# A change to a kernel

A Trainium2 kernel in Tile. Each change is traced through the code before it is run; then its result is given, and at the end why.

## The inputs

From the reference program:

~~~python
kernel_name = 'mk_flamingo_gated_d1_seqx_r4_635fb9'
~~~

The reference program's inputs, by name, type and shape:

~~~text
x: float32 [32, 128, 512]
ctx_512: float32 [32, 128, 128]
g_xattn: float32 [1]
g_ffn: float32 [1]
L0_xattn_Wq: float32 [2048, 512]
L0_xattn_w_kc_q: float32 [16, 128, 384]
L0_xattn_w_kc_kv: float32 [16, 128, 128]
L0_xattn_W_qr: float32 [16, 384, 64]
L0_xattn_W_kr: float32 [16, 128, 64]
L0_xattn_Wo: float32 [512, 2048]
L0_ffn_router: float32 [512, 8]
L0_ffn_w_up_gate: float32 [8, 512, 704]
L0_ffn_w_down: float32 [8, 352, 512]
L0_ffn_shared_w_up_gate: float32 [512, 2816]
L0_ffn_shared_w_down: float32 [1408, 512]
~~~

## The kernel

This version passes the check below. Parts that the changes do not touch are left out, as marked.

~~~python
from contextlib import ExitStack
import concourse.bass as bass
import concourse.tile as tile
from concourse import mybir
from concourse.bass import ts
from concourse.masks import make_identity
from concourse._compat import with_exitstack
F32 = mybir.dt.float32
FR = mybir.dt.float32r
I32 = mybir.dt.int32
U32 = mybir.dt.uint32
U16 = mybir.dt.uint16
AF = mybir.ActivationFunctionType
ALU = mybir.AluOpType
AX = mybir.AxisListType
PSUM = bass.MemoryType.PSUM
DRAM = bass.MemoryType.DRAM
P = 128
B, S, D = 32, 128, 512
T = B * S
H, K, DC, DCQ, R = 16, 128, 128, 384, 64
E, TOPK, I, J = 8, 2, 352, 1408
CAP = (T * TOPK * 5 + E * 4 - 1) // (E * 4)
EPS = 1e-5
ND = D // P
GB = 2
GT = GB * S
NG = B // GB
NT = T // P
RT = 4
NWARM = 12
NIT = 4
NCT = CAP // P
HP = 4
NJ = J // P
NQA = 3 * (K + R) + D
SG = 4
ST = SG * P
ICH = [(0, 128), (128, 128), (256, 96)]
CGS = [(0, 4), (4, 4), (8, 2)]
# ... lines 41 to 60 left out
):
    nc = tc.nc
    XH, XL, PSA = nc.vector, nc.gpsimd, 1
    LN_ENG, PLO_ENG = nc.vector, (nc.gpsimd, nc.gpsimd)
    PIN0, PIN1, PINS = 3, 31, [nc.tensor.engine, nc.scalar.engine, nc.vector.engine]
    NPF = 3
    NXG, NPL, NXF = 4, 2, 2
    mm = nc.tensor.matmul
    def f32(ap):
        return ap.bitcast(F32)
    def split(hi, lo, src, hi_eng=None, lo_eng=None):
        he = hi_eng or nc.scalar
        if he is nc.scalar:
            nc.scalar.copy(hi, src)
        else:
            he.tensor_copy(hi, src)
        (lo_eng or nc.vector).tensor_tensor(lo, src, f32(hi), ALU.subtract)
    def planes(out, src, eng):
        (eng.copy if eng is nc.scalar else eng.tensor_copy)(out, src.bitcast(U16).rearrange("p (d t) -> p t d", t=2))
    def join(out, pl):
        nc.vector.tensor_copy(
            out.bitcast(U16).rearrange("p c (s t) -> p c s t", t=2), pl.rearrange("p (t c) s -> p c s t", t=2)
        )
    def mm3(ps, w, x, start, stop):
        (wh, wl), (xh, xl) = w, x
        mm(ps, wh, xh, start=start, stop=False)
        mm(ps, wh, xl, start=False, stop=False)
        mm(ps, wl, xh, start=False, stop=stop)
    dram = ctx.enter_context(tc.tile_pool(name="dram", bufs=1, space=DRAM))
    x1_d = dram.tile([T, D], F32, name="x1_d")
    xn_d = dram.tile([T, 2 * D], U16, name="xn_d")
    xnT_d = dram.tile([P, ND, T], F32, name="xnT_d")
    NSLOT = E * CAP
    NIDS = NSLOT + T * TOPK
    ids_d = [dram.tile([NIDS, 1], I32, name=f"ids_d{i}") for i in range(NIT)]
    eo_d = dram.tile([NSLOT, D], F32, name="eo_d")
    const = ctx.enter_context(tc.tile_pool(name="const", bufs=1))
    ident = const.tile([P, P], F32, name="ident")
    make_identity(nc, ident)
    ones = const.tile([P, P], F32, name="ones")
    nc.gpsimd.memset(ones, 1.0)
    upper = const.tile([P, P], F32, name="upper")
    nc.gpsimd.memset(upper, 1.0)
    nc.gpsimd.affine_select(
        out=upper, in_=upper, pattern=[[1, P]], compare_op=ALU.is_gt, fill=0.0, base=0, channel_multiplier=-1
    )
    nhalf = const.tile([P, 1], F32, name="nhalf")
    nc.gpsimd.memset(nhalf, -0.5)
    iota_e = const.tile([P, E], F32, name="iota_e")
    tok_id = const.tile([P, NT], I32, name="tok_id")
    dump_id = const.tile([P, NT * TOPK], F32, name="dump_id")
    iota_ei = const.tile([P, E], I32, name="iota_ei")
    nc.gpsimd.iota(iota_ei, pattern=[[1, E]], base=0, channel_multiplier=0)
    nc.vector.tensor_copy(iota_e, iota_ei)
    nc.gpsimd.iota(tok_id, pattern=[[P, NT]], base=0, channel_multiplier=1)
    dump_i = const.tile([P, NT * TOPK], I32, name="dump_i")
    nc.gpsimd.iota(dump_i, pattern=[[1, NT * TOPK]], base=NSLOT, channel_multiplier=NT * TOPK)
    nc.vector.tensor_copy(dump_id, dump_i)
    dump_v = dump_id.rearrange("p (t k) -> p t k", k=TOPK)
    tg_x = const.tile([P, 1], F32, name="tg_x")
    tg_f = const.tile([P, 1], F32, name="tg_f")
    wt_all = const.tile([P, NT, TOPK], F32, name="wt_all")
    ids_in = const.tile([P, NIT, E, NCT], I32, name="ids_in")
    ids = const.tile([P, E, NCT], I32, name="ids")
    gidx_all = const.tile([P, NT, TOPK], I32, name="gidx_all")
    def load_shared(m, raw, up, dn):
        for gu in range(2):
            r = raw(gu)
            v = r.rearrange("p (c m) -> p c m", c=ND)
            nc.sync.dma_start(
                out=v, in_=s_up_gate[:, gu * J + m * P : gu * J + (m + 1) * P].rearrange("(c p) m -> p c m", p=P)
            )
            split(up[0][:, :, gu, :], up[1][:, :, gu, :], v)
        r = raw(2)
        nc.sync.dma_start(out=r, in_=s_down[ts(m, P), :])
        split(dn[0], dn[1], r)
        return up, dn
    with ExitStack() as c1:
        ac = c1.enter_context(tc.tile_pool(name="ac", bufs=1))
        ones_r = ac.tile([P, P], FR, name="ones_r")
        nc.vector.tensor_copy(ones_r, ones)
        upper_r = ac.tile([P, P], FR, name="upper_r")
        nc.vector.tensor_copy(upper_r, upper)
        cos_sb = ac.tile([P, DC], F32, name="cos_sb")
        sin_sb = ac.tile([P, DC], F32, name="sin_sb")
        router_s = ac.tile([P, ND, P], FR, name="router_s")
        fold = ac.tile([2 * E, E], F32, name="fold")
        nc.vector.tensor_tensor(fold, ident[: 2 * E, :E], ident[: 2 * E, E : 2 * E], ALU.add)
        qw = tc.tile_pool(name="qw", bufs=1, side="right")
        qwp = qw.__enter__()
        weff = [qwp.tile([P, ND, H * R], FR, name=f"weff{i}") for i in range(2)]
        wkr_s = [qwp.tile([P, H, R], FR, name=f"wkr{i}") for i in range(2)]
        vw = c1.enter_context(tc.tile_pool(name="vw", bufs=2, reuse_waits="tile"))
        wvo = {}
        xp = c1.enter_context(tc.tile_pool(name="xp", bufs=2, reuse_waits="tile"))
        lnp = c1.enter_context(tc.tile_pool(name="lnp", bufs=5, reuse_waits="tile"))
        smp = c1.enter_context(tc.tile_pool(name="smp", bufs=3, reuse_waits="tile"))
        ps_a = c1.enter_context(tc.tile_pool(name="ps_a", bufs=PSA, space=PSUM))
        ps_b = c1.enter_context(tc.tile_pool(name="ps_b", bufs=8-2*PSA, space=PSUM))
        def pair(pool, shape, tag, name, **kw):
            return [pool.tile(shape, FR, tag=f"{tag}{i}", name=f"{name}_{i}", **kw) for i in range(2)]
        def layernorm(src, name):
            st = smp.tile([P, nc.vector.BN_STATS_DIM], F32, tag="bst", name=f"bst_{name}")
            nc.vector.bn_stats(st, src)
            mv = smp.tile([P, nc.vector.BN_AGGR_DIM], F32, tag="bmv", name=f"bmv_{name}")
            nc.vector.bn_aggr(mv, st)
            ve = smp.tile([P, 1], F32, tag="ve", name=f"ve_{name}")
            nc.vector.tensor_scalar(ve, mv[:, 1:2], EPS, None, ALU.add)
            rstd = smp.tile([P, 1], F32, tag="rstd", name=f"rstd_{name}")
            nc.gpsimd.tensor_tensor(rstd, ve, nhalf, ALU.pow)
            def rest():
                xn = lnp.tile([P, D], F32, tag="xn", name=f"xn_{name}")
                nc.vector.tensor_scalar(xn, src, mv[:, 0:1], rstd, ALU.subtract, ALU.mult)
                return xn
            return rest
        def to_planes(xn, name):
            pl = lnp.tile([P, 2 * D], U16, tag="xn", name=f"pl_{name}")
            planes(pl.rearrange("p (t d) -> p t d", t=2), xn, LN_ENG)
            return pl
        def dma_transpose(pl, name):
            plT = lnp.tile([P, 2 * ND, P], U16, tag="xn", name=f"plT_{name}")
            nc.sync.dma_start(out=plT, in_=pl, transpose=True)
            return plT
        staged = {}
        def stage_q(hp):
            st = vw.tile([P, 2 * HP * D], F32, tag=f"wvo{hp % 2}", name=f"stq_{hp}")
            v = st[:, : 2 * NQA].rearrange("p (h f) -> p h f", h=2)
            nc.sync.dma_start(out=v, in_=wqa[hp])
            staged[hp] = [(v[:, hh, : 3 * (K + R)], v[:, hh, 3 * (K + R) :]) for hh in range(2)]
        def prepare_q(hp):
            pw = ps_b.tile([P, ND, 2, R], F32, tag="psb", name=f"pw_{hp}")
            pa = ps_b.tile([P, 2, R], F32, tag="psb", name=f"pa_{hp}")
            for hh, (ab, _) in enumerate(staged[hp]):
                for c in range(3):
                    mm(pa[:, hh, :], ab[:, ts(c, K)], ab[:, 3 * K + c * R : 3 * K + (c + 1) * R], start=(c == 0), stop=(c == 2))
            a_sb = smp.tile([P, 2, R], F32, tag="a_sb", name=f"a_{hp}", bufs=2)
            nc.vector.tensor_copy(a_sb, pa)
            for hh, (_, w) in enumerate(staged.pop(hp)):
                for dc in range(ND):
                    mm(pw[:, dc, hh, :], w[:, ts(dc, P)], a_sb[:, hh, :], start=True, stop=True)
            pv = pw.rearrange("p c h r -> p c (h r)")
            split(weff[0][:, :, ts(hp, 2 * R)], weff[1][:, :, ts(hp, 2 * R)], pv, nc.vector)
        def wvo_tiles(hf):
            return [vw.tile([P, 2 * HP, D], FR, tag=f"wvo{i}", name=f"wvo{hf}_{i}") for i in range(2)]
        def stage_vo(h):
            hf, n = divmod(h, 2 * HP)
            if n == 0:
                st = xp.tile([P, 2 * HP, DC], F32, tag="xin", name=f"stkv_{hf}", bufs=3)
                nc.sync.dma_start(out=st, in_=wkckv[h : h + 2 * HP].rearrange("h k d -> k h d"))
                staged["kv", hf] = st
            wo = lnp.tile([P, D], F32, tag="xn", name=f"sto_{h}")
            nc.sync.dma_start(out=wo, in_=wo_t[ts(h, K), :])
            staged["wo", h] = wo
        def prepare_vo(h):
            hf, n = divmod(h, 2 * HP)
            if n == 0 and hf == 1:
                wvo[1] = wvo_tiles(1)
            if ("wo", h) not in staged:
                stage_vo(h)
            kckv = staged["kv", hf][:, n, :]
            wo = staged.pop(("wo", h))
            pv = ps_b.tile([P, D], F32, tag="psb", name=f"pv_{h}")
            mm(pv, kckv, wo, start=True, stop=True)
            split(wvo[hf][0][:, n, :], wvo[hf][1][:, n, :], pv, nc.vector)
        groups = {}
        def load_group(g):
            xin = xp.tile([P, GB, D], F32, tag="xin", name=f"xin_{g}", bufs=3)
            nc.sync.dma_start(out=xin, in_=x[GB * g : GB * (g + 1)].rearrange("b s d -> s b d"))
            kv = xp.tile([P, GB, DC], F32, tag="kv", name=f"kv_{g}", bufs=1)
            nc.sync.dma_start(out=kv, in_=kvc[GB * g : GB * (g + 1)].rearrange("b l d -> l b d"))
            groups[g] = dict(xin=xin, kv=kv)
        def rope_group(g):
            st = groups[g]
            kv = st["kv"]
            kr = xp.tile([P, GB, DC], F32, tag="kr", name=f"kr_{g}", bufs=1)
            rot = xp.tile([P, GB, DC], F32, tag="rot", name=f"rot_{g}", bufs=1)
            hd = DC // 2
            bc = lambda a: a.unsqueeze(1).to_broadcast([P, GB, a.shape[-1]])
            nc.gpsimd.tensor_tensor(rot[:, :, :hd], kv[:, :, hd:], bc(sin_sb[:, :hd]), ALU.mult)
            nc.gpsimd.tensor_tensor(rot[:, :, hd:], kv[:, :, :hd], bc(sin_sb[:, hd:]), ALU.mult)
            nc.gpsimd.tensor_tensor(kr, kv, bc(cos_sb), ALU.mult)
            nc.gpsimd.tensor_tensor(kr, kr, rot, ALU.add)
            st["kr"] = kr
            krs = pair(xp, [P, GB, DC], "krs", f"krs_{g}", bufs=2)
            split(krs[0], krs[1], kr, nc.gpsimd, nc.gpsimd)
            st["krs"] = krs
        def norm_group(g):
            st = groups[g]
            st["ln"] = [layernorm(st["xin"][:, b, :], f"a{g}_{b}") for b in range(GB)]
        def norm_group_rest(g):
            st = groups[g]
            st["xn"] = []
            for b, rest in enumerate(st["ln"]):
                xn = rest()
                st["xn"].append(xn if g == 0 else dma_transpose(to_planes(xn, f"a{g}_{b}"), f"a{g}_{b}"))
        def transpose_group(g):
            st = groups[g]
            xT = pair(xp, [P, ND, GT], "xT", f"xT_{g}", bufs=1)
            if g > 0:
                xfs = [lnp.tile([P, ND, P], F32, tag="pf", name=f"xf_{g}_{b}", bufs=NPF) for b in range(GB)]
                for xf, pl in zip(xfs, st["xn"]):
                    join(xf, pl)
                for b, xf in enumerate(xfs):
                    split(xT[0][:, :, ts(b, P)], xT[1][:, :, ts(b, P)], xf, XH, XL)
            for d2 in range(ND // 2) if g == 0 else ():
                pt = ps_b.tile([P, 2, GT], F32, tag="psb", name=f"ptx_{g}_{d2}")
                for c in range(2):
                    for b in range(GB):
                        nc.tensor.transpose(pt[:, c, ts(b, P)], st["xn"][b][:, ts(2 * d2 + c, P)], ident)
                split(xT[0][:, ts(d2, 2), :], xT[1][:, ts(d2, 2), :], pt)
            st["xT"] = xT
        def transpose_rope(g):
            st = groups[g]
            pk = ps_b.tile([P, GT], F32, tag="psb", name=f"pk_{g}")
            for b in range(GB):
                nc.tensor.transpose(pk[:, ts(b, P)], st["kr"][:, b, :], ident)
            krT = pair(xp, [P, GT], "krT", f"krT_{g}", bufs=1)
            split(krT[0], krT[1], pk)
            st["krT"] = krT
        def project(g, hf, j2):
            st = groups[g]
            if j2 == 0:
                st["qk", hf] = [xp.tile([P, HP, GT], F32, tag=t, name=f"{t}_{g}_{hf}", bufs=1) for t in ("qT", "kT")]
            qT, kT = st["qk", hf]
            xT, krT = st["xT"], st["krT"]
            pq = ps_b.tile([P, 2, GT], F32, tag="psb", name=f"pq_{g}_{hf}_{j2}")
            for c in range(2):
# ... lines 288 to 294 left out
            pk = ps_b.tile([P, 2, GT], F32, tag="psb", name=f"pkr_{g}_{hf}_{j2}")
# ... lines 296 to 303 left out
        def scores(u):
# ... lines 305 to 307 left out
            psc = ps_a.tile([P, 2, HP * S], F32, tag="psa", name=f"psc_{n}")
# ... lines 309 to 313 left out
            nmx = smp.tile([P, 2 * HP], F32, tag="mx", name=f"mx_{n}")
            nc.vector.tensor_reduce(nmx, psv, AX.X, ALU.max, negate=True)
            p = xp.tile([P, 2 * HP, S], F32, tag="p", name=f"p_{n}", bufs=1)
            sm = smp.tile([P, 2 * HP], F32, tag="sm", name=f"sm_{n}")
# ... lines 318 to 322 left out
        def normalize(u):
# ... lines 324 to 326 left out
            rs = smp.tile([P, 2 * HP], F32, tag="rs", name=f"rs_{n}")
            nc.vector.reciprocal(rs, sm)
            bc = lambda a: a.unsqueeze(2).to_broadcast([P, 2 * HP, S])
            (nc.gpsimd if g == 0 and hf == 0 else nc.vector).tensor_tensor(p, p, bc(rs), ALU.mult)
            probs[u] = []
            for par in range(2):
                pl = lnp.tile([P, 2, HP * S], U16, tag="ppl", name=f"ppl_{n}_{par}", bufs=2)
                planes(pl, p[:, ts(par, HP), :].rearrange("p h s -> p (h s)"), nc.scalar)
                t = lnp.tile([P, 2 * HP, S], U16, tag="pplT", name=f"pplT_{n}_{par}", bufs=2)
                nc.sync.dma_start(out=t, in_=pl.rearrange("p t d -> p (t d)"), transpose=True)
                probs[u].append(t)
        def transpose_probs(u):
            pts = []
            pfs = [lnp.tile([P, HP, S], F32, tag="pf", name=f"pf_{u}_{par}", bufs=NPF) for par in range(2)]
            for pf, pl in zip(pfs, probs.pop(u)):
                join(pf, pl)
            for par, pf in enumerate(pfs):
                pT = pair(smp, [P, HP * S], "pT", f"pT_{u}_{par}", bufs=2)
                split(pT[0], pT[1], pf.rearrange("p h s -> p (h s)"), nc.scalar, PLO_ENG[par])
                pts.append(pT)
            probs[u, "T"] = pts
        def contexts(u):
            g, hf, b = u
            krs = [t[:, b, :] for t in groups[g]["krs"]]
            cTs = []
            for par, pT in enumerate(probs.pop((u, "T"))):
                pc = ps_b.tile([P, HP * S], F32, tag="psb", name=f"pc_{u}_{par}")
                mm3(pc, krs, pT, start=True, stop=True)
                cT = pair(smp, [P, HP * S], "cT", f"cT_{u}_{par}", bufs=2)
                split(cT[0], cT[1], pc)
                cTs.append(cT)
            ctxs[u] = cTs
        def outputs(u):
            g, hf, b = u
            cTs = ctxs.pop(u)
            po = ps_b.tile([P, D], F32, tag="psb", name=f"po_{u}")
            for n in range(2 * HP):
                par, j = divmod(n, HP)
                h = 2 * (hf * HP + j) + par
                mm3(po, [t[:, ts(j, S)] for t in cTs[par]], [w[:, h % (2 * HP), :] for w in wvo[hf]], start=(n == 0), stop=(n == 2 * HP - 1))
            ctxs[u] = po
        def add_outputs(u):
            g, hf, b = u
            xb = groups[g]["xin"][:, b, :]
            nc.vector.scalar_tensor_tensor(xb, ctxs.pop(u), tg_x, xb, ALU.mult, ALU.add)
            if hf == 1:
                t = g * GB + b
                nc.sync.dma_start(out=x1_d[ts(t, P), :], in_=xb)
                xn2[t] = layernorm(xb, f"f{t}")
        def norm2(t):
            pl = to_planes(xn2.pop(t)(), f"f{t}")
            nc.sync.dma_start(out=xn_d[ts(t, P), :], in_=pl)
            xn2[t] = dma_transpose(pl, f"f{t}")
        lgs, lgTs, xn2, xnTs = {}, [], {}, {}
        rgroups = [(t, min(4, NT - 4 - t)) for t in range(0, NT - 4, 4)] + [(NT - 4, 2), (NT - 2, 2)]
        rgroup = {t + i: (r, i) for r, (t, n) in enumerate(rgroups) for i in range(n)}
        def transpose_norm(t):
            xnT = lnp.tile([P, ND, P], F32, tag="pf", name=f"xnT_{t}", bufs=NPF)
            join(xnT, xn2.pop(t))
            if t % GB == 0:
                xnTs[t // GB] = pair(smp, [P, ND, GT], "xnT", f"xnT_{t // GB}", bufs=1)
            hi, lo = (w[:, :, ts(t % GB, P)] for w in xnTs[t // GB])
            split(hi, lo, xnT, XH, XL)
            nc.sync.dma_start(out=xnT_d[:, :, ts(t, P)], in_=xnT)
        def logits(g):
            xnT = xnTs.pop(g)
            plT = ps_b.tile([P, GT], F32, tag="psb", name=f"plT_{g}")
            for dc in range(ND):
                for w in xnT:
                    mm(plT, router_s[:, dc, :], w[:, dc, :], start=(dc == 0 and w is xnT[0]), stop=(dc == ND - 1 and w is xnT[1]))
            lgT = smp.tile([2 * E, GT], F32, tag="lgT", name=f"lgT_{g}", bufs=1)
            nc.scalar.copy(lgT, plT[: 2 * E, :])
            lgTs.append((g, lgT))
        def finish_logits():
            while lgTs:
                g, lgT = lgTs.pop(0)
                plg = ps_b.tile([P, GB, E], F32, tag="psb", name=f"plg_{g}")
                for b in range(GB):
                    mm(plg[:, b, :], lgT[:, ts(b, P)], fold, start=True, stop=True)
                r, i = rgroup[g * GB]
                if i == 0:
                    lgs[r] = smp.tile([P, RT, E], F32, tag="lg", name=f"lg_{r}")
                nc.vector.tensor_copy(lgs[r][:, i : i + GB, :], plg)
        cum = ac.tile([P, RT + 1, E], FR, name="cum")
        nc.vector.tensor_scalar(cum, ones[:, : (RT + 1) * E].rearrange("p (t e) -> p t e", e=E), 0.0, None, ALU.mult)
        def route(r):
            lg = lgs.pop(r)
            t0, RT = rgroups[r]
            tl = slice(t0, t0 + RT)
            top = smp.tile([P, RT, 8], F32, tag="top", name=f"top_{r}")
            ix = smp.tile([P, RT, 8], U32, tag="ix", name=f"ix_{r}")
# ... lines 418 to 421 left out
            ixf = smp.tile([P, RT, TOPK], F32, tag="ixf", name=f"ixf_{r}")
            nc.vector.tensor_copy(ixf, ix[:, :, :TOPK])
            oh = smp.tile([P, RT, TOPK, E], F32, tag="oh", name=f"oh_{r}")
            for k in range(TOPK):
                nc.vector.tensor_tensor(
                    oh[:, :, k, :],
# ... lines 428 to 431 left out
            mask = smp.tile([P, RT, E], FR, tag="mask", name=f"mask_{r}")
# ... lines 433 to 438 left out
            ppos = ps_b.tile([P, RT, E], F32, tag="psb", name=f"ppos_{r}")
            flat = lambda a: a.rearrange("p t e -> p (t e)")
            mm(flat(ppos), upper_r, flat(mask), start=True, stop=False)
            mm(flat(ppos), ones_r, flat(cum[:, :RT, :]), start=False, stop=True)
            yield
            for k in range(TOPK):
                nc.vector.tensor_tensor(oh[:, :, k, :], oh[:, :, k, :], ppos, ALU.mult)
            pos = smp.tile([P, RT, TOPK], F32, tag="pos", name=f"pos_{r}")
            nc.vector.tensor_reduce(pos, oh, AX.X, ALU.add)
            valid = smp.tile([P, RT, TOPK], F32, tag="valid", name=f"valid_{r}")
            nc.vector.tensor_scalar(valid, pos, float(CAP), None, ALU.is_lt)
            dst = smp.tile([P, RT, TOPK], F32, tag="dst", name=f"dst_{r}")
            nc.vector.scalar_tensor_tensor(dst, ixf, float(CAP), pos, ALU.mult, ALU.add)
# ... lines 452 to 454 left out
            dsti = smp.tile([P, RT, TOPK], I32, tag="dsti", name=f"dsti_{r}")
            nc.vector.tensor_copy(dsti, dst)
            for b in range(RT):
                t = t0 + b
                for k in range(TOPK):
                    nc.gpsimd.indirect_dma_start(
                        out=ids_d[(b * TOPK + k) % NIT],
                        out_offset=bass.IndirectOffsetOnAxis(ap=dsti[:, b, k : k + 1], axis=0),
                        in_=tok_id[:, t : t + 1],
                        in_offset=None,
                    )
            yield
            src = smp.tile([P, RT, TOPK], F32, tag="src", name=f"src_{r}")
            nc.vector.tensor_scalar(src, pos, float(CAP - 1), None, ALU.min)
            nc.vector.scalar_tensor_tensor(src, ixf, float(CAP), src, ALU.mult, ALU.add)
            nc.vector.tensor_copy(gidx_all[:, tl, :], src)
            ew = smp.tile([P, RT], F32, tag="ew", name=f"ew_{r}")
            nc.vector.tensor_tensor(ew, top[:, :, 1], top[:, :, 0], ALU.subtract)
            nc.scalar.activation(ew, ew, AF.Exp)
            cw = smp.tile([P, RT, TOPK], F32, tag="cw", name=f"cw_{r}")
            den = smp.tile([P, RT], F32, tag="den", name=f"den_{r}")
            nc.vector.tensor_scalar(den, ew, 1.0, None, ALU.add)
            nc.vector.reciprocal(cw[:, :, 0], den)
            nc.vector.tensor_tensor(cw[:, :, 1], ew, cw[:, :, 0], ALU.mult)
            nc.vector.tensor_tensor(cw, cw, valid, ALU.mult)
            nc.vector.tensor_scalar(wt_all[:, tl, :], cw, tg_f, None, ALU.mult)
        units = [(g, hf, b) for g in range(NG) for hf in range(2) for b in range(GB)]
        warm = ps_a.tile([P, P], F32, tag="psa", name="warm")
        def keep_warm(n):
            for i in range(n):
                mm(warm, ones, ones, start=(i == 0), stop=(i == n - 1))
# ... lines 486 to 491 left out
        wkr_f = xp.tile([P, H, R], F32, tag="p", name="wkr_f", bufs=1)
        nc.sync.dma_start(out=wkr_f, in_=wkr)
        split(wkr_s[0], wkr_s[1], wkr_f)
        for hp in range(2, HP):
            stage_q(hp)
        rope_group(0)
        norm_group(0)
        router_sb = xp.tile([P, HP, GT], F32, tag="kT", name="router_sb", bufs=1)
        router_sb = router_sb[:, 0, : ND * E].rearrange("p (c e) -> p c e", e=E)
        nc.sync.dma_start(out=router_sb, in_=router.rearrange("(c p) e -> p c e", p=P))
        nc.vector.tensor_scalar(router_s, ones.unsqueeze(1).to_broadcast([P, ND, P]), 0.0, None, ALU.mult)
        split(router_s[:, :, :E], router_s[:, :, E : 2 * E], router_sb)
        for tg, g in ((tg_x, g_xattn), (tg_f, g_ffn)):
            nc.sync.dma_start(out=tg, in_=g.to_broadcast([P, 1]))
            nc.scalar.activation(tg, tg, AF.Tanh)
        zero_i = xp.tile([P, HP, GT], I32, tag="qT", name="zero_i", bufs=1)[:, 0, : NIDS // P]
# ... lines 508 to 510 left out
        n = len(units)
        routes = [iter(())]
        cps, c0 = [], {}
        def start_shared():
            qw.__exit__(None, None, None)
            c0["pool"] = cps[0] = ctx.enter_context(tc.tile_pool(name="cw", bufs=10, reuse_waits="tile", side="right"))
            raw = xp.tile([P, ND, GT], F32, tag="xin", name="c0x", bufs=3)
            nc.sync.dma_start(out=raw, in_=xnT_d[:, :, :GT])
            c0["x"] = pair(xp, [P, ND, GT], "xT", "c0x", bufs=1)
            split(c0["x"][0], c0["x"][1], raw)
            c0["x1"] = xp.tile([P, GB, D], F32, tag="xin", name="c0x1", bufs=3)
            nc.sync.dma_start(out=c0["x1"], in_=x1_d[:GT, :].rearrange("(b p) d -> p b d", p=P))
        def slot(dt, name):
            return cps[0].tile([P, 8 * P], dt, tag="s", name=f"cw_{name}")
        def shared_weights(m, raw, name):
            up = [slot(FR, f"u{i}{name}").rearrange("p (c g m) -> p c g m", c=ND, g=2) for i in range(2)]
            dn = slot(FR, f"d{name}").rearrange("p (i d) -> p i d", i=2)
            return load_shared(m, raw, up, [dn[:, 0, :], dn[:, 1, :]])
        def raw0(m):
            return lambda i: lnp.tile([P, D], F32, tag="xn", name=f"c0r_{m}_{i}")
        def shared_piece(m):
            if m < NJ:
                w = c0["w", m]
                ps = ps_b.tile([P, 2, GT], F32, tag="psb", name=f"c0gu_{m}")
# ... lines 535 to 537 left out
                sg = xp.tile([P, 2 * HP, S], F32, tag="p", name=f"c0sg_{m}", bufs=1).rearrange("p h s -> p (h s)")[:, : 2 * GT]
                nc.scalar.activation(sg[:, :GT], ps[:, 0, :], AF.Silu)
                nc.vector.tensor_tensor(sg[:, GT:], ps[:, 1, :], sg[:, :GT], ALU.mult)
                h = pair(smp, [P, HP * S], "pT", f"c0h_{m}", bufs=2)
                h = [t[:, :GT] for t in h]
                split(h[0], h[1], sg[:, GT:])
                c0["h", m] = h
            if m == 0:
                c0["po"] = ps_a.tile([P, GB, D], F32, tag="psa", name="c0po")
            else:
                h, w = c0.pop(("h", m - 1)), c0.pop(("w", m - 1))
                for b in range(GB):
                    mm3(c0["po"][:, b, :], [t[:, ts(b, P)] for t in h], w[1], start=(m == 1), stop=(m == NJ))
        def end_shared():
            x1 = c0["x1"]
            nc.vector.scalar_tensor_tensor(x1, c0["po"], tg_f, x1, ALU.mult, ALU.add)
            nc.gpsimd.dma_start(out=x1_d[:GT, :].rearrange("(b p) d -> p b d", p=P), in_=x1)
        pieces = [0]
        def shared_pieces(k):
            for m in range(pieces[0], min(pieces[0] + k, NJ + 1)):
                shared_piece(m)
                if m + 3 < NJ:
                    c0["w", m + 3] = shared_weights(m + 3, raw0(m + 3), f"0_{m + 3}")
            pieces[0] += k
        def advance():
            for _ in routes[0]:
                break
        def finish_group(g):
            finish_logits()
            r, i = rgroup[g * GB + 1]
            if i == rgroups[r][1] - 1 and r < len(rgroups) - 2:
                routes[0] = route(r)
        def in_order(start, engines):
            last = {}
            for ins in nc.cur_bb.bb.instructions[start:]:
                if ins.engine in engines:
                    if ins.engine in last:
                        tc.add_manual_dep(
                            ins, last[ins.engine], mybir.DependencyInfo(mybir.DependencyClass.NoSync, mybir.DependencyReason.DATA),
                            reason="in_order",
                        )
                    last[ins.engine] = ins.name
        NQ = 2 * NG
        for q in range(NQ):
            g, hf = divmod(q, 2)
            u0, u1 = units[2 * q : 2 * q + 2]
            a0, a1 = units[2 * q - 2 : 2 * q] if q > 0 else (None, None)
            nxt = divmod(q + 1, 2) if q + 1 < NQ else None
            if q == PIN0:
                pin_start = len(nc.cur_bb.bb.instructions)
            if q == PIN1:
                in_order(pin_start, PINS)
            if q == 0:
                prepare_q(0)
                keep_warm(NWARM)
                norm_group_rest(0)
                transpose_group(0)
                transpose_rope(0)
                for j2 in range(2):
                    for hp in (2 * j2, 2 * j2 + 1):
                        if hp > 0:
                            prepare_q(hp)
                        if hp == 1:
                            wvo[0] = wvo_tiles(0)
                        if hp >= 2:
                            for h in (2 * hp - 4, 2 * hp - 3):
                                stage_vo(h)
                            stage_q(hp + 2)
                    project(0, 0, j2)
                load_group(1)
            if a0:
                contexts(a0)
            if hf == 1 and g > 0:
                norm2(g * GB - 1)
            if q > 0:
# ... lines 613 to 616 left out
            if q == NQ - 1:
                cps.append(None)
                start_shared()
            if hf == 1 and g + 2 < NG:
                load_group(g + 2)
            if a1:
                transpose_probs(a1)
            if hf == 0 and g >= 2:
                finish_group(g - 2)
            if hf == 1 and g + 1 < NG:
                transpose_rope(g + 1)
            scores(u0)
            if hf == 1 and g > 0:
                transpose_norm(g * GB - 2)
            if hf == 0 and g + 1 < NG:
                rope_group(g + 1)
                norm_group(g + 1)
            normalize(u0)
            if hf == 1 and g + 1 < NG:
                transpose_group(g + 1)
            if q == 0:
                for hp in (4, 5):
                    prepare_vo(2 * hp - 8)
                    prepare_vo(2 * hp - 7)
                    prepare_q(hp)
                    stage_q(hp + 2)
            if q == 1:
                for h in (10, 11):
                    prepare_vo(h)
            if hf == 0:
                advance()
            if a0:
                outputs(a0)
            if q == NQ - 1:
                c0["w", 0] = shared_weights(0, raw0(0), "0_0")
            if a1:
                contexts(a1)
            scores(u1)
            if q == 1:
                for h in (12, 13):
                    prepare_vo(h)
            if q == 0:
                prepare_vo(4)
                prepare_vo(5)
                prepare_q(6)
            transpose_probs(u0)
            if a0:
                add_outputs(a0)
            normalize(u1)
            if hf == 0 and g > 0:
                norm2(g * GB - 2)
            if hf == 0 and g + 1 < NG:
                norm_group_rest(g + 1)
            if hf == 1 and g > 0:
                transpose_norm(g * GB - 1)
            if nxt:
                project(*nxt, 0)
            if q == 1:
                prepare_vo(14)
                prepare_vo(15)
            if q == 0:
                prepare_vo(6)
                prepare_vo(7)
                prepare_q(7)
            advance()
            if a1:
                outputs(a1)
                add_outputs(a1)
            if q == NQ - 1:
                for m in (1, 2):
                    c0["w", m] = shared_weights(m, raw0(m), f"0_{m}")
            if hf == 1 and g > 0:
                logits(g - 1)
        contexts(u0)
# ... lines 691 to 694 left out
        contexts(u1)
        norm2(NT - 2)
        shared_pieces(1)
        outputs(u1)
        add_outputs(u1)
        norm2(NT - 1)
        for r in (routes[0], route(len(rgroups) - 2)):
            for _ in r:
                pass
        transpose_norm(NT - 2)
        shared_pieces(1)
        transpose_norm(NT - 1)
        shared_pieces(1)
        logits(NG - 1)
        shared_pieces(1)
        finish_logits()
        for _ in route(len(rgroups) - 1):
            pass
        shared_pieces(NJ + 1)
        end_shared()
        for i in range(NIT):
            nc.scalar.dma_start(
                out=ids_in[:, i], in_=ids_d[i][:NSLOT, :].rearrange("(e p c) o -> p e (c o)", e=E, c=NCT)
            )
        nc.gpsimd.tensor_tensor(ids_in[:, :2], ids_in[:, :2], ids_in[:, 2:], ALU.add)
        nc.gpsimd.tensor_tensor(ids, ids_in[:, 0], ids_in[:, 1], ALU.add)
    with ExitStack() as c2:
        eg_p = c2.enter_context(tc.tile_pool(name="eg_p", bufs=NXG, reuse_waits="tile"))
        ew_p = c2.enter_context(tc.tile_pool(name="ew_p", bufs=2, reuse_waits="tile"))
        ea_p = c2.enter_context(tc.tile_pool(name="ea_p", bufs=2, reuse_waits="tile"))
        e_po = c2.enter_context(tc.tile_pool(name="e_po", bufs=2, space=PSUM))
        e_pt = c2.enter_context(tc.tile_pool(name="e_pt", bufs=2, space=PSUM))
        e_ps = c2.enter_context(tc.tile_pool(name="e_ps", bufs=4, space=PSUM))
        weights = {}
        def load_expert(e):
            wug, wd = [], []
            for dc in range(ND):
                raw = ew_p.tile([P, 2 * I], F32, tag="wraw", name=f"wugr_{e}_{dc}")
                nc.sync.dma_start(out=raw, in_=w_up_gate[e, ts(dc, P), :])
                w = [ew_p.tile([P, 2 * I], FR, tag=f"wug{dc}_{i}", name=f"wug_{e}_{dc}_{i}") for i in range(2)]
                split(w[0], w[1], raw, nc.scalar, nc.vector)
                wug.append(w)
            for c, (lo, n) in enumerate(ICH):
                raw = ew_p.tile([P, D], F32, tag="wraw", name=f"wdr_{e}_{c}")
                nc.sync.dma_start(out=raw[:n, :], in_=w_down[e, lo : lo + n, :])
                w = [ew_p.tile([P, D], FR, tag=f"wd{c}_{i}", name=f"wd_{e}_{c}_{i}") for i in range(2)]
                split(w[0][:n, :], w[1][:n, :], raw[:n, :], nc.scalar, nc.vector)
                wd.append(w)
            weights[e] = (wug, wd)
        xgs, hs = {}, {}
        def gather(v):
            e, cg = v
            c0, n = CGS[cg]
            xgT = [ea_p.tile([P, ND, 512], FR, tag=f"xgT{i}", name=f"xgT_{e}_{cg}_{i}") for i in range(2)]
            for c in range(n):
                xg = eg_p.tile([P, 2 * D], U16, tag="xg", name=f"xg_{e}_{cg}_{c}")
                nc.gpsimd.indirect_dma_start(
                    out=xg,
                    out_offset=None,
                    in_=xn_d,
                    in_offset=bass.IndirectOffsetOnAxis(ap=ids[:, e, c0 + c : c0 + c + 1], axis=0),
                )
                pl = eg_p.tile([P, 2 * ND, P], U16, tag="pl", name=f"gpl_{e}_{cg}_{c}", bufs=NPL)
                nc.sync.dma_start(out=pl, in_=xg, transpose=True)
                xf = eg_p.tile([P, ND, P], F32, tag="xf", name=f"gx_{e}_{cg}_{c}", bufs=NXF)
# ... lines 760 to 762 left out
        def up_gate(v):
# ... lines 764 to 767 left out
            hT = [ea_p.tile([P, len(ICH), 512], FR, tag=f"hT{i}", name=f"hT_{e}_{cg}_{i}") for i in range(2)]
            for c, (lo, m) in enumerate(ICH):
                pg = e_ps.tile([P, 512], F32, tag="pgu", name=f"pg_{e}_{cg}_{c}")
                pu = e_ps.tile([P, 512], F32, tag="pgu", name=f"pu_{e}_{cg}_{c}")
# ... lines 772 to 777 left out
                sg = ea_p.tile([P, 512], F32, tag="sg", name=f"sg_{e}_{cg}_{c}")
                nc.scalar.activation(sg[:m, :n], pg[:m, :n], AF.Silu)
                hm = ea_p.tile([P, 512], F32, tag="hm", name=f"hm_{e}_{cg}_{c}")
# ... lines 781 to 783 left out
        def down(v):
# ... lines 785 to 788 left out
            for c in range(n):
                po = e_po.tile([P, D], F32, tag="peo", name=f"peo_{e}_{cg}_{c}")
                for k, (lo, m) in enumerate(ICH):
                    mm3(po, [t[:m, k, ts(c, P)] for t in hT], [w[:m, :] for w in wd[k]], start=(k == 0), stop=(k == len(ICH) - 1))
                eo = ew_p.tile([P, D], F32, tag="eo", name=f"eo_{e}_{cg}_{c}", bufs=4)
                nc.scalar.copy(eo, po)
                last["eo"] = nc.sync.dma_start(
                    out=eo_d[e * CAP : (e + 1) * CAP, :].rearrange("(p c) d -> p c d", c=NCT)[:, c0 + c, :], in_=eo
                )
        sw, last, sx = [], {}, {}
        groups = [(t, min(SG, NT - t)) for t in range(GB, NT, SG)]
        def load_x(gi, tiles, raw):
            t0, nt = groups[gi]
            w = nt * P
            sx[gi] = []
            for dc in range(ND):
                r = raw(dc)[:, :w]
                nc.sync.dma_start(out=r, in_=xnT_d[:, dc, t0 * P : t0 * P + w])
                xs = [tiles[2 * i + dc // 2][:, dc % 2 * ST : dc % 2 * ST + w] for i in range(2)]
                split(xs[0], xs[1], r)
                sx[gi].append(xs)
        steps = [(e, cg) for e in range(E) for cg in range(len(CGS))]
        load_expert(0)
        for i in range(-1, len(steps) + 1):
            if 0 <= i < len(steps) and steps[i][1] == 0 and steps[i][0] + 1 < E:
                load_expert(steps[i][0] + 1)
            if i + 1 < len(steps):
# ... lines 816 to 820 left out
            if i in (14, 15, 16):
                with tc.issue_after(last["eo"].ins):
                    raw = lambda j: ew_p.tile([P, 2 * I], F32, tag="wraw", name=f"raw_{i}_{j}")[:, :D]
                    if i == 14:
                        load_x(0, [slot(FR, f"x0_{j}") for j in range(4)], raw)
                    else:
                        sw.append(shared_weights(i - 15, raw, f"1_{i}"))
    with ExitStack() as c3:
        sw_p = c3.enter_context(tc.tile_pool(name="sw_p", bufs=1, reuse_waits="tile"))
        sx_p = c3.enter_context(tc.tile_pool(name="sx_p", bufs=2, reuse_waits="tile"))
        s_ps = c3.enter_context(tc.tile_pool(name="s_ps", bufs=4, space=PSUM))
        s_po = c3.enter_context(tc.tile_pool(name="s_po", bufs=SG, space=PSUM))
        raw = lambda name: (lambda i: sx_p.tile([P, D], F32, tag="raw", name=f"raw_{name}_{i}", bufs=4))
        for m in range(len(sw), NJ):
            up = [sw_p.tile([P, ND, 2, P], FR, name=f"sug_{m}_{i}") for i in range(2)]
            dn = [sw_p.tile([P, D], FR, name=f"swd_{m}_{i}") for i in range(2)]
            sw.append(load_shared(m, raw(f"w{m}"), up, dn))
            if m == 4:
                load_x(1, [sx_p.tile([P, 2 * ST], FR, tag=f"sx{j}", name=f"sx_1_{j}", bufs=1) for j in range(4)], raw("x1"))
        of = out.rearrange("b s d -> (b s) d")
        def load_x1(t):
            x1 = sx_p.tile([P, D], F32, tag="x1", name=f"x1_{t}", bufs=5)
            nc.sync.dma_start(out=x1, in_=x1_d[ts(t, P), :])
            return x1
        def combine(t, x1):
            for k in range(TOPK):
                eo = sx_p.tile([P, D], F32, tag="eo", name=f"eo{k}_{t}", bufs=3)
                nc.gpsimd.indirect_dma_start(
                    out=eo,
                    out_offset=None,
                    in_=eo_d,
                    in_offset=bass.IndirectOffsetOnAxis(ap=gidx_all[:, t, k : k + 1], axis=0),
                )
                nc.vector.scalar_tensor_tensor(x1, eo, wt_all[:, t, k : k + 1], x1, ALU.mult, ALU.add)
        def combine_group(gi):
# ... lines 856 to 858 left out
            last = gi == len(groups) - 1
            for f in (combine, shared) if last else (shared, combine):
                for t, x1 in x1s.items():
                    f(t, x1)
# ... lines 863 to 871 left out
        for i in range(len(steps) + 1):
            if i < len(steps):
                gi, m = steps[i]
                w = groups[gi][1] * P
                pg = s_ps.tile([P, ST], F32, tag="sgu", name=f"spg_{gi}_{m}")
                pu = s_ps.tile([P, ST], F32, tag="sgu", name=f"spu_{gi}_{m}")
                for gu, ps in enumerate((pg, pu)):
                    for dc in range(ND):
                        mm3(ps[:, :w], [t[:, dc, gu, :] for t in sw[m][0]], sx[gi][dc], start=(dc == 0), stop=(dc == ND - 1))
                sg = sx_p.tile([P, ST], F32, tag="ssg", name=f"ssg_{gi}_{m}", bufs=1)
                nc.scalar.activation(sg[:, :w], pg[:, :w], AF.Silu)
                hm = sx_p.tile([P, ST], F32, tag="shm", name=f"shm_{gi}_{m}", bufs=1)
                nc.vector.tensor_tensor(hm[:, :w], pu[:, :w], sg[:, :w], ALU.mult)
                hT[gi, m] = [sx_p.tile([P, ST], FR, tag=f"shT{i}", name=f"shT_{gi}_{m}_{i}") for i in range(2)]
                split(hT[gi, m][0][:, :w], hT[gi, m][1][:, :w], hm[:, :w], nc.scalar, nc.vector)
            if i >= 1:
                gi, m = steps[i - 1]
                if m == 0:
                    pos[gi] = [s_po.tile([P, D], F32, tag="spo", name=f"spo_{gi}_{b}") for b in range(groups[gi][1])]
                h = hT.pop((gi, m))
                for b, po in enumerate(pos[gi]):
                    mm3(po, [t[:, ts(b, P)] for t in h], sw[m][1], start=(m == 0), stop=(m == NJ - 1))
                if m == NJ - 1:
                    combine_group(gi)
                    if gi + 2 < len(groups):
                        if gi % 2 == 0:
                            tiles = [slot(FR, f"x{gi + 2}_{j}") for j in range(4)]
                        else:
                            tiles = [sx_p.tile([P, 2 * ST], FR, tag=f"sx{j}", name=f"sx_{gi + 2}_{j}", bufs=1) for j in range(4)]
                        load_x(gi + 2, tiles, raw(f"x{gi + 2}"))
def _rope_tables():
    import numpy as np
    inv = (1.0 / np.float32(10000.0) ** (np.arange(0, DC, 2, dtype=np.float32) / np.float32(DC))).astype(np.float32)
    f = (np.arange(S, dtype=np.float32)[:, None] * inv[None, :]).astype(np.float64)
    sin = np.repeat(np.sin(f), 2, axis=-1).astype(np.float32)
    cos = np.repeat(np.cos(f), 2, axis=-1).astype(np.float32)
    sin[:, : DC // 2] = -sin[:, : DC // 2]
    return cos, sin
# ... lines 910 to 912 left out
):
# ... lines 914 to 945 left out
    for name, a in ins.items():
        a = np.ascontiguousarray(a)
        arrays[f"in_{name}"] = a
        args.append(nc.dram_tensor(f"in_{name}", a.shape, mybir.dt.from_np(a.dtype), kind="ExternalInput").ap())
    args.append(nc.dram_tensor("out_0", (B, S, D), F32, kind="ExternalOutput").ap())
# ... lines 951 to 955 left out
~~~

## The check

Each version is built for the chip and then run in the instruction-level simulator with its race detector on. The run must end, and the outputs must be finite and agree with the reference within bounds. A version can fail by a data race, a semaphore race, a deadlock, NaN or inf, wrong values, a read of memory that it has not written, or a refusal by the build. The simulator fills memory that was never written with NaN and refuses most reads of bytes that still belong to an earlier tile. Tile gives a tile its slot at its first write; tiles of one tag take their slots in the order in which the code first writes them, while other ready work may be reordered; a deadlock over slots is found when the kernel is built.

## Change 1, to the kernel above

~~~diff
--- before.py
+++ after.py
@@ -99,28 +99,32 @@
     make_identity(nc, ident)
     ones = const.tile([P, P], F32, name="ones")
     nc.gpsimd.memset(ones, 1.0)
-    upper = const.tile([P, P], F32, name="upper")
+    scratch = tc.tile_pool(name="scratch", bufs=1)
+    sp = scratch.__enter__()
+    upper = sp.tile([P, P], F32, name="upper")
     nc.gpsimd.memset(upper, 1.0)
     nc.gpsimd.affine_select(
         out=upper, in_=upper, pattern=[[1, P]], compare_op=ALU.is_gt, fill=0.0, base=0, channel_multiplier=-1
     )
+    upper_r = const.tile([P, P], FR, name="upper_r")
+    nc.vector.tensor_copy(upper_r, upper)
     nhalf = const.tile([P, 1], F32, name="nhalf")
     nc.gpsimd.memset(nhalf, -0.5)
     iota_e = const.tile([P, E], F32, name="iota_e")
     tok_id = const.tile([P, NT], I32, name="tok_id")
     dump_id = const.tile([P, NT * TOPK], F32, name="dump_id")
-    iota_ei = const.tile([P, E], I32, name="iota_ei")
+    iota_ei = sp.tile([P, E], I32, name="iota_ei")
     nc.gpsimd.iota(iota_ei, pattern=[[1, E]], base=0, channel_multiplier=0)
     nc.vector.tensor_copy(iota_e, iota_ei)
     nc.gpsimd.iota(tok_id, pattern=[[P, NT]], base=0, channel_multiplier=1)
-    dump_i = const.tile([P, NT * TOPK], I32, name="dump_i")
+    dump_i = sp.tile([P, NT * TOPK], I32, name="dump_i")
     nc.gpsimd.iota(dump_i, pattern=[[1, NT * TOPK]], base=NSLOT, channel_multiplier=NT * TOPK)
     nc.vector.tensor_copy(dump_id, dump_i)
+    scratch.__exit__(None, None, None)
     dump_v = dump_id.rearrange("p (t k) -> p t k", k=TOPK)
     tg_x = const.tile([P, 1], F32, name="tg_x")
     tg_f = const.tile([P, 1], F32, name="tg_f")
     wt_all = const.tile([P, NT, TOPK], F32, name="wt_all")
-    ids_in = const.tile([P, NIT, E, NCT], I32, name="ids_in")
     ids = const.tile([P, E, NCT], I32, name="ids")
     gidx_all = const.tile([P, NT, TOPK], I32, name="gidx_all")
     def load_shared(m, raw, up, dn):
@@ -139,8 +143,6 @@
         ac = c1.enter_context(tc.tile_pool(name="ac", bufs=1))
         ones_r = ac.tile([P, P], FR, name="ones_r")
         nc.vector.tensor_copy(ones_r, ones)
-        upper_r = ac.tile([P, P], FR, name="upper_r")
-        nc.vector.tensor_copy(upper_r, upper)
         cos_sb = ac.tile([P, DC], F32, name="cos_sb")
         sin_sb = ac.tile([P, DC], F32, name="sin_sb")
         router_s = ac.tile([P, ND, P], FR, name="router_s")
@@ -153,7 +155,7 @@
         vw = c1.enter_context(tc.tile_pool(name="vw", bufs=2, reuse_waits="tile"))
         wvo = {}
         xp = c1.enter_context(tc.tile_pool(name="xp", bufs=2, reuse_waits="tile"))
-        lnp = c1.enter_context(tc.tile_pool(name="lnp", bufs=5, reuse_waits="tile"))
+        lnp = c1.enter_context(tc.tile_pool(name="lnp", bufs=6, reuse_waits="tile"))
         smp = c1.enter_context(tc.tile_pool(name="smp", bufs=3, reuse_waits="tile"))
         ps_a = c1.enter_context(tc.tile_pool(name="ps_a", bufs=PSA, space=PSUM))
         ps_b = c1.enter_context(tc.tile_pool(name="ps_b", bufs=8-2*PSA, space=PSUM))
@@ -193,7 +195,7 @@
             for hh, (ab, _) in enumerate(staged[hp]):
                 for c in range(3):
                     mm(pa[:, hh, :], ab[:, ts(c, K)], ab[:, 3 * K + c * R : 3 * K + (c + 1) * R], start=(c == 0), stop=(c == 2))
-            a_sb = smp.tile([P, 2, R], F32, tag="a_sb", name=f"a_{hp}", bufs=2)
+            a_sb = lnp.tile([P, 2, R], F32, tag="pf", name=f"a_{hp}", bufs=NPF)
             nc.vector.tensor_copy(a_sb, pa)
             for hh, (_, w) in enumerate(staged.pop(hp)):
                 for dc in range(ND):
@@ -247,12 +249,10 @@
         def norm_group(g):
             st = groups[g]
             st["ln"] = [layernorm(st["xin"][:, b, :], f"a{g}_{b}") for b in range(GB)]
-        def norm_group_rest(g):
+        def norm_group_rest(g, b):
             st = groups[g]
-            st["xn"] = []
-            for b, rest in enumerate(st["ln"]):
-                xn = rest()
-                st["xn"].append(xn if g == 0 else dma_transpose(to_planes(xn, f"a{g}_{b}"), f"a{g}_{b}"))
+            xn = st["ln"][b]()
+            st.setdefault("xn", []).append(xn if g == 0 else dma_transpose(to_planes(xn, f"a{g}_{b}"), f"a{g}_{b}"))
         def transpose_group(g):
             st = groups[g]
             xT = pair(xp, [P, ND, GT], "xT", f"xT_{g}", bufs=1)
@@ -566,6 +566,8 @@
             finish_logits()
             r, i = rgroup[g * GB + 1]
             if i == rgroups[r][1] - 1 and r < len(rgroups) - 2:
+                for _ in routes[0]:
+                    pass
                 routes[0] = route(r)
         def in_order(start, engines):
             last = {}
@@ -590,7 +592,8 @@
             if q == 0:
                 prepare_q(0)
                 keep_warm(NWARM)
-                norm_group_rest(0)
+                for b in range(GB):
+                    norm_group_rest(0, b)
                 transpose_group(0)
                 transpose_rope(0)
                 for j2 in range(2):
@@ -643,7 +646,9 @@
             if q == 1:
                 for h in (10, 11):
                     prepare_vo(h)
-            if hf == 0:
+            if hf == 0 and g + 1 < NG:
+                norm_group_rest(g + 1, 0)
+            if hf == 1:
                 advance()
             if a0:
                 outputs(a0)
@@ -666,7 +671,7 @@
             if hf == 0 and g > 0:
                 norm2(g * GB - 2)
             if hf == 0 and g + 1 < NG:
-                norm_group_rest(g + 1)
+                norm_group_rest(g + 1, 1)
             if hf == 1 and g > 0:
                 transpose_norm(g * GB - 1)
             if nxt:
@@ -712,6 +717,7 @@
             pass
         shared_pieces(NJ + 1)
         end_shared()
+        ids_in = xp.tile([P, NIT, E, NCT], I32, tag="p", name="ids_in", bufs=1)
         for i in range(NIT):
             nc.scalar.dma_start(
                 out=ids_in[:, i], in_=ids_d[i][:NSLOT, :].rearrange("(e p c) o -> p e (c o)", e=E, c=NCT)
~~~

### Trace

1. The hunks, in diff order:
   - `upper`, `iota_ei` and `dump_i` move from `const` to a new pool `scratch`, exited early. `upper_r` moves from `ac` to `const`, and its copy comes forward. `ids_in` leaves `const`.
   - `lnp` goes from `bufs=5` to 6, which touches tag "xn".
   - `a_sb` moves from `smp` "a_sb" to `lnp` "pf" (`NPF` = 3 slots).
   - `norm_group_rest` takes `b`. The call for b=0 moves ahead of `outputs(a0)`; the call for b=1 keeps its place.
   - `finish_group` drains the old route before replacing it.
   - The mid-loop `advance()` moves from hf 0 to hf 1.
   - `ids_in` becomes an `xp` tile of tag "p".

2. Constants. `CGS` covers 4+4+2 = 10 chunks, so NCT = 10 and CAP = 1280. CAP = T*10/32 gives T = 4096, so NT = 32, NG = 16 and NQ = 32. The pinned span runs from q=3 to q=30, with PE, ACT and DVE in code order there.

3. Scratch pool. Could a later tile overwrite `upper` before it is read? Its reader `nc.vector.tensor_copy(upper_r, upper)` precedes `scratch.__exit__`, as do the copies from `iota_ei` and `dump_i`. Tile makes the release depend on all accessors, so an `ac` tile landing there waits. `const` takes `upper_r` while `scratch` is open. Likewise `ac` takes `cum` after `vw`, `xp` and `lnp` are opened, so a pool accepts tiles late. `scratch` is the innermost open pool on its side at its exit. The only printed uses of the three names lie before the exit.

4. `upper_r`. Its reader is `mm(flat(ppos), upper_r, ...)` in `route`. It is written by VectorE from an SBUF tile after GpSimd's `affine_select`, and Tile supplies that cross-engine wait. The name is visible to the closure and the dtype remains FR.

5. Space. "xn" grows by one 2048-byte slot. Savings during `c1`: `upper` 512, `iota_ei` 32, `dump_i` 256, `ids_in` 4*8*10*4 = 1280, `a_sb` two slots of 512 = 1024, together 3104. `upper_r` nets to zero there. The sum falls by 1056 bytes. In the later phases `const` gains 512 and loses 2080. The refusal for space closes.

6. `a_sb` in "pf". Its 512 bytes fit a 2 KiB slot. First writes in q=0: a_0 to a_6, then the two `pf` tiles of u0, then a_7. Could a_7 block? It needs one of three slots; a_6 ends with its `pw` matmuls, which wait on nothing later. The `pf` pair of u0 depends on `scores(u0)`, fed by weff of hp 0 to 3, all earlier in the tag. In q=1, `project(0, 1, 1)` needs a_7, yet nothing ahead of a_7 in the tag needs that projection. There is no cycle.

7. `norm_group_rest`. Group 0 runs b=0,1 before `transpose_group(0)`. At q=0, `load_group(1)` and `norm_group(1)` precede the new call, so `st["ln"]` exists. `setdefault` appends b=0 then b=1, and `zip(xfs, st["xn"])` at hf 1 sees both in order. At q=30 (g=15) both calls are guarded off. The new kernel-level `b` is shadowed by every function's own `b`.

8. "xn" slots, middle trip g=5. Order: A (group 6, b 0: xn, pl, plT), C (`norm2(8)`), B (group 6, b 1), D (`norm2(9)` at hf 1). Do the held plT tiles starve a later one? When D begins, A, C and B hold three of six; D's xn, pl and plT take the other three. C is freed by `transpose_norm(8)`, A and B by `transpose_group(6)`, both after D in code. If slots rotated strictly, B's plT would land on A's; but the old order with five slots would equally have put B's pl on C's held plT under pinned DVE order, and that version passes. Slots therefore come from what is free, as Tile's description says. In q=0 the four `sto_` tiles are consumed by `prepare_vo(0)` to `prepare_vo(3)` before A, leaving room.

9. A new wait on DVE. A's `rest` needs `rstd` from GpSimd's pow, which follows `rope_group(g+1)` in code. There `krs` has two slots, and krs_{g+1} needs krs_{g-1}, last read by `contexts(a1)`, now later than A's `rest`. Is this a circle? Suppose GpSimd stalls at the `krs` split. DVE then stalls at `rest`. PE must still reach `contexts(a1)`: `outputs(a0)` needs cT tiles split before the stall, and `contexts(a1)` needs pT tiles from `transpose_probs(a1)`, also earlier, including their GpSimd low halves. PSUM asks for one `po` and two `pc`, three of six "psb" slots, four with a held `ppos`. PE gets through, krs_{g-1} is released and GpSimd moves on. It is a delay only.

10. The statistics tiles have `bufs=3`: A, B and C were the maximum held, and A now ends sooner. No new demand arises.

11. `advance`. Per group there were three advances (hf 0 mid, hf 0 end, hf 1 end); now hf 0 end, hf 1 mid, hf 1 end. A route for r=0 starts at g=3 and has six before the next at g=5. The drain makes completion certain before `cum` is used again. The last pinned start, r=6 at g=15, gets three and is finished by `for r in (routes[0], route(len(rgroups) - 2))`. `ppos` held from hf 0 end to hf 1 mid spans one `po` consumed at once, a short `pc` pair, `pq` and `pk`: fewer than six needed at once. Some route lines are left out; the printed yields suffice here.

12. `ids_in` on tag "p". It uses 1280 of 4096 bytes. The previous holder, c0sg_10, is read by `split` inside `shared_pieces(NJ + 1)`, before the new tile; Tile orders the DMAs after that release. Four DMAs fill all NIT rows before the GpSimd adds. The result `ids` is in `const`, and `xp` is open until `c1` ends. The adds are all-int32, which the Trainium skill's GPSIMD page gives as exact on that engine.

13. Transposes. All are still issued from `nc.sync`, one stream, so the DMA page's warning about two transposing streams does not arise.

14. Weighing. The riskiest change is A's early `rest`, behind GpSimd's `krs` wait; it closes because `contexts(a1)` needs only work issued before that `rest`. The tag moves and the pool exit close by Tile's releases. The forecast is that the version passes, the remaining doubt being slot deadlock at build.

Verdict before the run: it passes the check (chance of passing: 83 in 100).

### Result

The version passed the check.

## Why change 1 passed

A near version read memory that it had not written, or went out of bounds:

~~~text
RuntimeError: Attempt to read data for sbuf tensor gidx_all_100 (id: 20) accessed memory that's uninitialized
~~~

From that version to this one:

~~~diff
--- before.py
+++ after.py
@@ -567,4 +567,6 @@
             r, i = rgroup[g * GB + 1]
             if i == rgroups[r][1] - 1 and r < len(rgroups) - 2:
+                for _ in routes[0]:
+                    pass
                 routes[0] = route(r)
         def in_order(start, engines):
@@ -647,4 +649,6 @@
             if hf == 0 and g + 1 < NG:
                 norm_group_rest(g + 1, 0)
+            if hf == 1:
+                advance()
             if a0:
                 outputs(a0)
~~~

The easiest place to break was `route`, a generator that does its work only when resumed. Its last part, after the last `yield`, writes `gidx_all[:, tl, :]` and `wt_all`, and `routes[0] = route(r)` drops whatever is unfinished. This change removed the middle `advance()` under `hf == 0`.

Routes 0 to 5 each have two groups, that is four trips of q, before replacement. With the end-of-trip `advance()` alone that is four resumes. With `if hf == 1: advance()` it is six, as before the change. The added `for _ in routes[0]: pass` finishes the old generator whatever the count. Route 6 is drained after the loop in either case.

The near version had neither line. Its message says `gidx_all` was read uninitialized, which fits abandoned tails; the likely reader is the indirect gather in `combine`. Four resumes complete a generator of two yields, so `route` must hold at least two more yields in its left-out lines. The deciding rule comes from the code: a Python generator emits nothing past the point it was resumed to. Either differing hunk alone should suffice, since six resumes sufficed before and the drain finishes the old generator whatever the count; neither alone was run. The chip's own behaviour is untested here.

The trace in hindsight. Step 11 decided it: its six resumes and its "The drain makes completion certain" are right. A statement there is false: "the printed yields suffice here". Two yields are printed, needing three resumes; the near version gave four and still left `gidx_all` unwritten, so there are at least four yields. The claim that `ppos` is held "from hf 0 end to hf 1 mid" rested on that count, hence on left-out lines, and is false too.

The recounted figures hold: 3104 saved against 2048 added in step 5, and 1280 of 4096 bytes in step 12. Step 8's free-slot rule was inferred from the earlier pass. The result settles the build doubt over slot deadlock in steps 6, 8 and 9.

To carry over. When a change moves or removes a resume of a generator that emits instructions, count the resumes before the generator is replaced, and look for a drain ahead of the replacement, especially where some yields are not visible.
